# A change to a kernel

A Trainium2 kernel in raw Bass for eight cores. Each change is traced through the code before it is run; then its result is given, and at the end why.

## The inputs

From the reference program:

~~~python
kernel_name = 'mk_sandwich_d1_jaxref_4096_957ae6'
~~~

The reference program's inputs, by name, type and shape, before any split over the cores:

~~~text
L0_attn_u: float32 [4, 4096, 4096]
L0_attn_Lambda_ri: float32 [64, 2]
L0_attn_p_ri: float32 [64, 2]
L0_attn_q_ri: float32 [64, 2]
L0_attn_Vc_ri: float32 [64, 64, 2]
L0_attn_Ct_ri: float32 [1, 64, 2]
L0_attn_Bp: float32 [64, 1]
L0_attn_D: float32 [1]
L0_attn_log_step: float32 [1]
L0_ffn_gate_qweight: int32 [512, 11008]
L0_ffn_gate_scales: float32 [32, 11008]
L0_ffn_gate_qzeros: int32 [32, 1376]
L0_ffn_gate_g_idx: int32 [4096]
L0_ffn_up_qweight: int32 [512, 11008]
L0_ffn_up_scales: float32 [32, 11008]
L0_ffn_up_qzeros: int32 [32, 1376]
L0_ffn_up_g_idx: int32 [4096]
L0_ffn_down_qweight: int32 [1376, 4096]
L0_ffn_down_scales: float32 [86, 4096]
L0_ffn_down_qzeros: int32 [86, 512]
L0_ffn_down_g_idx: int32 [11008]
~~~

## The kernel

This version passes the check below. Parts that the changes do not touch are left out, as marked.

~~~python
import numpy as np
import ml_dtypes
import concourse.bass as bass
import concourse.mybir as mybir
from concourse.bass_utils import run_bass_kernel_spmd
F32 = mybir.dt.float32
BF16 = mybir.dt.bfloat16
U16 = mybir.dt.uint16
AF = mybir.ActivationFunctionType
ALU = mybir.AluOpType
P = 128
D = 4096
TOK = 2048
NT = TOK // P
INTER = 11008
NCH = INTER // P
EPS = 1e-5
NPL = 4
NG = 8
NBANK = 5
GB = [5, 6, 3, 4]
UB = [0, 1, 2, 7]
XSB = 7
NGRP = 22
RING = 4
NMG = 8
NKB = 11
TGW = 16384
UNITS = [(mg, kb) for mg in range(NMG) for kb in range(NKB)]
REM = [(0, 0), (2, 0), (0, 1), (2, 1), (1, 0), (1, 1)]
def inter_order():
    out = []
    for c in range(NCH):
        p = np.arange(P)
        if c < 80:
            kb, r = divmod(c, 8)
            s, h = divmod(r, 2)
            out.append(1024 * kb + 8 * p + 4 * h + s)
        else:
            third, nib = REM[c - 80]
            out.append(10240 + 2 * (128 * third + p) + nib)
    return np.concatenate(out)
def build_program():
    nc = bass.Bass("TRN2", target_bir_lowering=False)
    def dram_in(name, shape, dt):
        return nc.dram_tensor(name, list(shape), dt, kind="ExternalInput")
    x_h = dram_in("x", [TOK, D], F32)
# ... lines 48 to 50 left out
    tan_h = dram_in("tan", [2, 2048], F32)
    tab128_h = dram_in("tab128", [P, 544], F32)
    tab32_h = dram_in("tab32", [32, 608], F32)
    idb_h = dram_in("idb", [P, P], BF16)
    zero_h = dram_in("zero", [1, P], BF16)
    qw_h = {m: dram_in("qw" + m, [NCH, P, 1024], U16) for m in "gu"}
    sc_h = {m: dram_in("sc" + m, [NCH, D], F32) for m in "gu"}
# ... lines 58 to 64 left out
    out_h = nc.dram_tensor("out", [TOK, D], F32, kind="ExternalOutput")
    x1_h = nc.dram_tensor("x1_scr", [TOK, D], F32, kind="Internal")
    kpad_h = nc.dram_tensor("kpad_scr", [4224], BF16, kind="Internal")
    zc_h = {m: nc.dram_tensor("zc_" + m, [NCH, D], U16, kind="Internal") for m in "gu"}
    zcd_h = nc.dram_tensor("zc_d", [NCH, D], U16, kind="Internal")
    hs_h = nc.dram_tensor("h_scr", [4, P, NCH, 512], BF16, kind="Internal")
    wd_h = nc.dram_tensor("wd_scr", [NMG, P, NCH, 512], BF16, kind="Internal")
    base = (nc.sbuf_base + 31) // 32 * 32
    top = nc.sbuf_top
    def sba(name, shape, dt, at):
        nbytes = int(np.prod(shape[1:])) * mybir.dt.size(dt)
        assert at % 32 == 0 and base + at + nbytes <= top, (name, at, nbytes)
        return nc.alloc_sbuf_tensor_at(name, list(shape), dt, offset=base + at)
    def run(start, end):
        cur = [start]
        def place(name, shape, dt):
            at = (cur[0] + 31) // 32 * 32
            cur[0] = at + int(np.prod(shape[1:])) * mybir.dt.size(dt)
            assert cur[0] <= end, (name, cur[0], end)
            return sba(name, shape, dt, at)
        return place
    XT = 3936
    R0 = XT + 131072
    keep = run(0, XT)
    ident = keep("ident", [P, P], BF16)
    ssm = keep("ssm_s", [P, 12], F32)
    eps_t = keep("eps_t", [P, 1], F32)
    mv1, mv2, mv3, mv4 = (keep(f"mv{i}", [P, 2 * NT], F32) for i in (1, 2, 3, 4))
# ... lines 93 to 99 left out
    xt = sba("xt", [P, 65536], BF16, XT)
    xps = xt[:].ap[0][0]
    def xt_ap(col, dims):
        return bass.AP(xt[:].tensor, xt[:].offset + col, [[xps, P]] + dims)
    def ubf(c):
        return xt[:, 3 * TGW + c * 512 + 256:3 * TGW + c * 512 + 384]
    def uT(c):
        return xt[:, 3 * TGW + c * 512 + 384:3 * TGW + c * 512 + 512]
    pa = run(XT, XT + 32768)
    tan = pa("tan_s", [P, 2048], F32)
    dd = pa("dd", [P, 2048], F32)
# ... lines 111 to 143 left out
    toep = sba("toep", [P, D], BF16, R0)
    xb = [sba(f"xb{i}", [P, D], F32, R0 + 8192 + 16384 * i) for i in range(3)]
    yb = sba("yb", [P, D], F32, R0 + 57344)
    x1n = [sba(f"x1n{i}", [P, 1024], BF16, R0 + 73728 + 2048 * i) for i in range(2)]
# ... lines 148 to 168 left out
    xrow = [sba("xrow0", [P, D], F32, R0 + 40960), sba("xrow1", [P, D], F32, XT + 120832)]
    ring = [sba(f"ring{i}", [P, 2048], BF16, R0 + 57344 + 4096 * i) for i in range(RING)]
    pbank = [nc.psum_tensor(f"pb{i}", [P, 512], F32).__enter__() for i in range(8)]
    def pbf(i):
        return pbank[i][:].bitcast(BF16)
    def colap(t, off, dims, rows=P):
        a = t[:]
        return bass.AP(a.tensor, a.offset + off, [[a.ap[0][0], rows]] + dims)
    def twice(t, n):
        return colap(t, 0, [[0, 2], [1, n]])
    sems = {}
    for nm in ["d_par", "d_tn0", "d_tn1", "d_tn2", "d_tn3", "d_tab", "d_id", "d_z", "d_zst", "d_kp", "d_t0", "d_t1", "d_t2", "d_t3",
               "d_x00", "d_x01", "d_x10", "d_x11", "d_x20", "d_x21",
               "d_x1s0", "d_x1s1",
               "d_g0", "d_g1", "d_u0", "d_u1", "d_wl", "d_wst", "d_hst",
               "d_hl0", "d_hl1", "d_hl2", "d_hl3",
               "d_r0", "d_r1", "d_r2", "d_r3", "d_xw0", "d_xw1",
               "d_o0", "d_o1", "d_o2", "d_o3",
               "p_a", "p_u", "p_conv", "p_xs", "p_g", "p_up", "p_d",
               "v_seq", "v_a", "v_dd", "v_vec", "v_rec", "v_z", "v_s1", "v_y", "v_s2", "v_x1", "v_s3",
               "v_wg", "v_wu", "v_wd", "v_h", "v_s4", "v_f",
               "a_seq", "a_a", "a_s1", "a_un", "a_uT", "a_r2", "a_nbx", "a_x1n", "a_xt",
               "a_silu", "a_ev", "a_f"]:
        sems[nm] = nc.alloc_semaphore(name=nm)
    for q in range(NGRP):
        sems[f"d_h{q}"] = nc.alloc_semaphore(name=f"d_h{q}")
    S = type("S", (), sems)
    d_x = [[S.d_x00, S.d_x01], [S.d_x10, S.d_x11], [S.d_x20, S.d_x21]]
    d_tn = [S.d_tn0, S.d_tn1, S.d_tn2, S.d_tn3]
    d_t = [S.d_t0, S.d_t1, S.d_t2, S.d_t3]
    d_x1s = [S.d_x1s0, S.d_x1s1]
    d_w = {"g": [S.d_g0, S.d_g1], "u": [S.d_u0, S.d_u1]}
    d_hl = [S.d_hl0, S.d_hl1, S.d_hl2, S.d_hl3]
    d_r = [S.d_r0, S.d_r1, S.d_r2, S.d_r3]
# ... lines 203 to 208 left out
    def W(eng, tag, sem, val):
        if val <= 0 or seen.get((tag, sem.name), 0) >= val:
            return
        seen[(tag, sem.name)] = val
        eng.wait_ge(sem, val)
    def n_g(t, g):
        return NG * t + NG - g
    def tg_outer(m, i):
        return (m == "g" and i == 0) or (m == "u" and i == NCH - 1)
    def n_plane(m, i, s):
        if s == NPL - 1:
            return 7 * i + 7
        return 7 * i + (4 + s if tg_outer(m, i) else 1 + s)
    def n_bank(m, i, tg):
        if tg_outer(m, i) and tg < 3:
            return 7 * i + tg + 1
        return 7 * i + 4 + tg
    def n_wgrp(M, q):
        return 25 * M + (25 if q == NGRP - 1 else q + 1)
    def n_obank(M, tt):
        return 25 * M + 22 + tt
    def extra(i):
        return 1 <= i <= 6
    def units_by(i):
        return min(len(UNITS), i + 1 + min(i, 6))
    blk = nc.Block().__enter__()
    @blk.sync
    def _(sy):
        sy.dma_start(out=ssm[:], in_=sp_h.ap()).then_inc(S.d_par, 16)
        sy.dma_start(out=vct[:], in_=vct_h.ap()).then_inc(S.d_par, 16)
        sy.dma_start(out=bp[:], in_=bp_h.ap()).then_inc(S.d_par, 16)
        for p in range(4):
            sy.dma_start(out=tan[0:64, 512 * p:512 * p + 512],
                         in_=bass.AP(tan_h, 512 * p, [[0, 64], [1, 512]])
                         ).then_inc(d_tn[p], 16)
        sy.dma_start(out=tab128[:], in_=tab128_h.ap()).then_inc(S.d_tab, 16)
        sy.dma_start(out=tab32[:], in_=tab32_h.ap()).then_inc(S.d_tab, 16)
        sy.dma_start(out=ident[:], in_=idb_h.ap()).then_inc(S.d_id, 16)
        sy.dma_start(out=bass.AP(kpad_h, 0, [[P, 1], [1, P]]),
                     in_=zero_h.ap()).then_inc(S.d_kp, 16)
        def load_x(t):
            for h in range(2):
                sy.dma_start(out=xb[t % 3][:, 2048 * h:2048 * h + 2048],
                             in_=bass.AP(x_h, t * P * D + 2048 * h, [[D, P], [1, 2048]])
                             ).then_inc(d_x[t % 3][h], 16)
        load_x(0)
        for m in "gu":
            sy.dma_start(out=zs[m][:], in_=zq_h[m].ap()).then_inc(S.d_z, 16)
        sy.dma_start(out=zsd[:], in_=zqd_h.ap()).then_inc(S.d_z, 16)
        load_x(1)
        sy.wait_ge(S.v_a, 5)
        sy.dma_start(out=bass.AP(kpad_h, P, [[P, 32], [1, P]]),
                     in_=ktb[:]).then_inc(S.d_kp, 16)
        sy.wait_ge(S.d_kp, 32)
        for k in range(4):
            sy.dma_start(out=toep[:, 1024 * k:1024 * k + 1024],
                         in_=bass.AP(kpad_h, 1 + 1024 * k, [[1, P], [1, 1024]])
                         ).then_inc(d_t[k], 16)
        load_x(2)
        def store_x1(t, h):
            sy.wait_ge(S.v_x1, 4 * t + 2 * h + 2)
            sy.dma_start(out=bass.AP(x1_h, t * P * D + 2048 * h, [[D, P], [1, 2048]]),
                         in_=xb[t % 3][:, 2048 * h:2048 * h + 2048]
                         ).then_inc(d_x1s[h], 16)
        def load_w(m, i):
            W(sy, "sy", v_w[m], NPL * (i - 1))
            ds = d_w[m][i % 2]
            sy.dma_start(out=qw[m][i % 2][:],
                         in_=bass.AP(qw_h[m], i * P * 1024, [[1024, P], [1, 1024]])
                         ).then_inc(ds, 16)
            sy.dma_start(out=sc[m][i % 2][:],
                         in_=bass.AP(sc_h[m], i * D, [[512, 8], [0, 16], [1, 512]])
                         ).then_inc(ds, 16)
            sy.dma_start(out=zz[m][i % 2][:],
                         in_=bass.AP(zc_h[m], i * D, [[512, 8], [0, 16], [1, 512]])
                         ).then_inc(ds, 16)
        sy.wait_ge(S.v_z, 3)
        for m in "gu":
            sy.dma_start(out=bass.AP(zc_h[m], 0, [[32, P], [D, NCH], [1, 32]]),
                         in_=zu[m][:]).then_inc(S.d_zst, 16)
        sy.dma_start(out=bass.AP(zcd_h, 0, [[2752, P], [1, 2752]]),
                     in_=zud[:]).then_inc(S.d_zst, 16)
        for m_ in range(NT):
            store_x1(m_, 0)
            store_x1(m_, 1)
            if m_ + 3 < NT:
                for h in range(2):
                    sy.wait_ge(d_x1s[h], 16 * (m_ + 1))
                sy.wait_ge(S.a_x1n, 4 * m_ + 4)
                load_x(m_ + 3)
            if m_ == NT - 3:
                sy.wait_ge(S.d_zst, 48)
                for h in range(2):
                    sy.wait_ge(d_x1s[h], 16 * (m_ + 1))
                sy.wait_ge(S.a_x1n, 4 * m_ + 4)
                load_w("g", 0)
            if m_ == NT - 2:
                for h in range(2):
                    sy.wait_ge(d_x1s[h], 16 * (m_ + 1))
                sy.wait_ge(S.a_x1n, 4 * m_ + 4)
                load_w("u", 0)
        for h in range(2):
            sy.wait_ge(d_x1s[h], 16 * NT)
        sy.wait_ge(S.a_x1n, 4 * NT)
        def load_unit(u):
            mg, kb = UNITS[u]
            sy.dma_start(out=qd[:], in_=bass.AP(qd_h, (mg * NKB + kb) * P * 1024,
                                                [[1024, P], [1, 1024]])
                         ).then_inc(S.d_wl, 16)
            if kb < 10:
                at = 8 * kb * D + 512 * mg
                sy.dma_start(out=sd[:, 0:512],
                             in_=bass.AP(sd_h, at, [[D, 8], [0, 16], [1, 512]])
                             ).then_inc(S.d_wl, 16)
                sy.dma_start(out=zd[:, 0:512],
                             in_=bass.AP(zcd_h, at, [[D, 8], [0, 16], [1, 512]])
                             ).then_inc(S.d_wl, 16)
                return
            for k, third in enumerate((0, 2, 1)):
                at = (80 + 2 * third) * D + 512 * mg
                sy.dma_start(out=sd[:, 512 * k:512 * k + 512],
                             in_=bass.AP(sd_h, at, [[D, 2], [0, 64], [1, 512]])
                             ).then_inc(S.d_wl, 16)
                sy.dma_start(out=zd[:, 512 * k:512 * k + 512],
                             in_=bass.AP(zcd_h, at, [[D, 2], [0, 64], [1, 512]])
                             ).then_inc(S.d_wl, 16)
        def store_unit(u):
            mg, kb = UNITS[u]
            n = 8 if kb < 10 else 6
            sy.wait_ge(S.v_wd, NPL * (u + 1))
            sy.dma_start(out=bass.AP(wd_h, mg * P * NCH * 512 + 8 * kb * 512,
                                     [[NCH * 512, P], [1, 512 * n]]),
                         in_=wdo[:, 0:512 * n]).then_inc(S.d_wst, 16)
        def store_h(i):
            sy.wait_ge(S.v_h, 4 * i + 4)
            sy.dma_start(out=bass.AP(hs_h, 512 * i, [[NCH * 512, P], [P * NCH * 512, 4], [1, 512]]),
                         in_=hT[:].rearrange("p (a b) -> p a b", a=4)).then_inc(S.d_hst, 16)
        def load_ring(n):
            M, q = divmod(n, NGRP)
            if n >= RING:
                W(sy, "sy", S.p_d, n_wgrp((n - RING) // NGRP, (n - RING) % NGRP))
            wide = min(4, NCH - 4 * q) * 512
            sy.dma_start(out=ring[n % RING][:, 0:wide],
                         in_=bass.AP(wd_h, (M % NMG) * P * NCH * 512 + q * 2048,
                                     [[NCH * 512, P], [1, wide]])
                         ).then_inc(d_r[n % RING], 16)
        def load_h(b, q):
            wide = min(4, NCH - 4 * q) * 512
            sy.dma_start(out=hb[:, q * 2048:q * 2048 + wide],
                         in_=bass.AP(hs_h, b * P * NCH * 512 + q * 2048,
                                     [[NCH * 512, P], [1, wide]])
                         ).then_inc(d_h[q], 16)
# ... lines 361 to 388 left out
        for tg in range(1, 4):
# ... lines 390 to 394 left out
                load_h(b + 1, k - 7 * NGRP)
    @blk.gpsimd
    def _(g):
        for h in range(2):
            g.wait_ge(d_x1s[h], 16 * NT)
        g.wait_ge(S.p_up, 7 * NCH)
        g.wait_ge(S.v_h, 4 * NCH)
        g.wait_ge(S.d_wst, 16 * len(UNITS))
        def load_xrow(j):
            g.dma_start(out=xrow[j % 2][:], in_=bass.AP(x1_h, j * P * D, [[D, P], [1, D]])
                        ).then_inc(d_xw[j % 2], 16)
        load_xrow(0)
        load_xrow(1)
        for j in range(NT):
            for h in range(2):
                g.wait_ge(S.v_f, 2 * j + h + 1)
                g.dma_start(out=bass.AP(out_h, j * P * D + 2048 * h, [[D, P], [1, 2048]]),
                            in_=orow[j % 4][:, 2048 * h:2048 * h + 2048]
                            ).then_inc(d_o[j % 4], 16)
            if j + 2 < NT:
                load_xrow(j + 2)
        for tt in range(4):
            g.wait_ge(d_o[tt], 128)
    @blk.scalar
    def _(sc_):
# ... lines 420 to 425 left out
        sc_.activation(out=step[:], in_=ssm[:, 10:11], func=AF.Exp).then_inc(S.a_a, 1)
# ... lines 427 to 430 left out
        def norm_u(t):
            nonlocal seq
            sc_.wait_ge(S.v_s1, t + 1)
            sc_.activation(out=r1[:, t:t + 1], in_=mv1[:, 2 * t + 1:2 * t + 2], func=AF.Ln,
                           bias=eps_t[:, 0:1]).then_inc(S.a_seq, 1)
            seq += 1
            sc_.wait_ge(S.a_seq, seq)
            sc_.activation(out=r1[:, t:t + 1], in_=r1[:, t:t + 1], func=AF.Exp,
                           scale=-0.5).then_inc(S.a_seq, 1)
            seq += 1
            sc_.wait_ge(S.a_seq, seq)
            sc_.mul(b1[:, t:t + 1], nm1[:, t:t + 1], r1[:, t:t + 1]).then_inc(S.a_seq, 1)
            seq += 1
            sc_.mul(s1[:, t:t + 1], ssm[:, 11:12], r1[:, t:t + 1]).then_inc(S.a_s1, 1)
            sc_.wait_ge(S.a_seq, seq)
            W(sc_, "a", S.p_u, NG * t)
            for h in (1, 0):
                sc_.activation(out=xt_ap(3 * TGW + 383 + 8192 * h, [[512, 16], [-1, 128]]),
                               in_=xb[t % 3][:, 2048 * h:2048 * h + 2048].rearrange(
                                   "p (a b) -> p a b", a=16),
                               func=AF.Identity, scale=r1[:, t:t + 1],
                               bias=b1[:, t:t + 1]).then_inc(S.a_un, 1)
        def copy_u(t, g):
            W(sc_, "a", S.p_u, n_g(t, g))
            if t > 0:
                W(sc_, "a", S.p_conv, n_g(t - 1, g))
            sc_.activation(out=xt_ap(3 * TGW + 4 * g * 512 + 384, [[512, 4], [1, 128]]),
                           in_=pbf(5 + g % 2)[:, 0:512].rearrange("p (a b) -> p a b", a=4),
                           func=AF.Identity).then_inc(S.a_uT, 1)
        def copy_x(t, s):
            sc_.wait_ge(S.p_xs, 4 * t + s + 1)
            W(sc_, "a", S.d_zst, 48)
            if t == NT - 2:
                W(sc_, "a", S.p_u, NG * NT)
            if t == NT - 1:
                W(sc_, "a", S.p_conv, NG * NT)
            sc_.activation(out=xt_ap((t // 4) * TGW + s * 512 + (t % 4) * 128,
                                     [[2048, 8], [1, 128]]),
                           in_=pbf(XSB).rearrange("p (a b) -> p a b", a=8),
                           func=AF.Identity).then_inc(S.a_xt, 1)
        def scale_y(t):
            nonlocal seq
            sc_.wait_ge(S.v_s2, t + 1)
            sc_.activation(out=r2[:, t:t + 1], in_=mv2[:, 2 * t + 1:2 * t + 2], func=AF.Ln,
                           bias=eps_t[:, 0:1]).then_inc(S.a_seq, 1)
            seq += 1
            sc_.wait_ge(S.a_seq, seq)
            sc_.activation(out=r2[:, t:t + 1], in_=r2[:, t:t + 1], func=AF.Exp,
                           scale=-0.5).then_inc(S.a_r2, 1)
            sc_.wait_ge(S.a_r2, t + 1)
            sc_.mul(nbx[:, t:t + 1], nm2[:, t:t + 1], r2[:, t:t + 1]).then_inc(S.a_nbx, 1)
        def norm_x1(t):
            nonlocal seq
            sc_.wait_ge(S.v_s3, t + 1)
            sc_.activation(out=r3[:, t:t + 1], in_=mv3[:, 2 * t + 1:2 * t + 2], func=AF.Ln,
                           bias=eps_t[:, 0:1]).then_inc(S.a_seq, 1)
            seq += 1
            sc_.wait_ge(S.a_seq, seq)
            sc_.activation(out=r3[:, t:t + 1], in_=r3[:, t:t + 1], func=AF.Exp,
                           scale=-0.5).then_inc(S.a_seq, 1)
            seq += 1
            sc_.wait_ge(S.a_seq, seq)
            sc_.mul(b3[:, t:t + 1], nm3[:, t:t + 1], r3[:, t:t + 1]).then_inc(S.a_seq, 1)
            seq += 1
            sc_.wait_ge(S.a_seq, seq)
        def part_x1(t, q):
            W(sc_, "a", S.p_xs, 4 * t + q - 1)
            sc_.activation(out=x1n[q % 2][:], in_=xb[t % 3][:, 1024 * q:1024 * q + 1024],
                           func=AF.Identity, scale=r3[:, t:t + 1],
                           bias=b3[:, t:t + 1]).then_inc(S.a_x1n, 1)
        norm_u(0)
        for g in range(NG - 1, -1, -1):
            copy_u(0, g)
        for t in range(NT + 1):
            if t >= 1:
                scale_y(t - 1)
            if t + 1 < NT:
                norm_u(t + 1)
            more = t + 1 < NT
            if more:
                copy_u(t + 1, 7)
                copy_u(t + 1, 6)
            if t >= 1:
                norm_x1(t - 1)
                part_x1(t - 1, 0)
                part_x1(t - 1, 1)
            if more:
                copy_u(t + 1, 5)
                copy_u(t + 1, 4)
            if t >= 1:
                copy_x(t - 1, 0)
                part_x1(t - 1, 2)
            if more:
                copy_u(t + 1, 3)
            if t >= 1:
                copy_x(t - 1, 1)
                part_x1(t - 1, 3)
            if more:
                copy_u(t + 1, 2)
            if t >= 1:
                copy_x(t - 1, 2)
            if more:
                copy_u(t + 1, 1)
            if t >= 1:
                copy_x(t - 1, 3)
            if more:
                copy_u(t + 1, 0)
        for i in range(NCH):
            for tg in range(4):
                sc_.wait_ge(S.p_g, n_bank("g", i, tg))
                W(sc_, "a", S.v_h, 4 * (i - 1) + tg + 1)
                sc_.activation(out=silu[tg][:], in_=pbank[GB[tg]][:],
                               func=AF.Silu).then_inc(S.a_silu, 1)
        for b in range(4):
            for mg in range(NMG):
                M = b * NMG + mg
                banks = GB if M % 2 == 0 else UB
                for tt in range(4):
                    sc_.wait_ge(S.p_d, n_obank(M, tt))
                    if M == 0:
                        W(sc_, "a", S.p_up, 7 * NCH)
# ... lines 552 to 579 left out
    def _(v):
        seq = 0
        def self_tick(inst):
            nonlocal seq
            inst.then_inc(S.v_seq, 1)
            seq += 1
# ... lines 586 to 609 left out
        def p22(i):
            return colap(pr4[i], 0, [[2, 2], [1, 2]])
# ... lines 612 to 630 left out
        def stats_x(t):
            for h in range(2):
                v.wait_ge(d_x[t % 3][h], 16 * (t // 3 + 1))
                for k in range(4 * h, 4 * h + 4):
                    self_tick(v.bn_stats(out=st1[t % 2][:, 6 * k:6 * k + 6],
                                         in_=xb[t % 3][:, 512 * k:512 * k + 512]))
            v.wait_ge(S.v_seq, seq)
            self_tick(v.bn_aggr(out=mv1[:, 2 * t:2 * t + 2], in_=st1[t % 2][:]))
            v.wait_ge(S.v_seq, seq)
            v.tensor_scalar(out=nm1[:, t:t + 1], in0=mv1[:, 2 * t:2 * t + 1], scalar1=-1.0,
                            scalar2=None, op0=ALU.mult).then_inc(S.v_s1, 1)
# ... lines 642 to 654 left out
        def kc(k):
            return colap(kk, k, [[8, 32]])
# ... lines 657 to 726 left out
        def stats_y(t):
            v.wait_ge(S.v_seq, seq)
            self_tick(v.bn_aggr(out=mv2[:, 2 * t:2 * t + 2], in_=st2[t % 2][:]))
            v.wait_ge(S.v_seq, seq)
            v.tensor_scalar(out=nm2[:, t:t + 1], in0=mv2[:, 2 * t:2 * t + 1], scalar1=-1.0,
                            scalar2=None, op0=ALU.mult).then_inc(S.v_s2, 1)
# ... lines 733 to 749 left out
        def take_y(t):
            v.wait_ge(S.a_s1, t + 1)
            for g in range(NG - 1, -1, -1):
                n = n_g(t, g)
                cut = yb[:, 512 * g:512 * g + 512]
                v.wait_ge(S.p_conv, n)
                v.scalar_tensor_tensor(out=cut, in0=xb[t % 3][:, 512 * g:512 * g + 512],
                                       scalar=s1[:, t:t + 1],
                                       in1=pbank[(n - 1) % NBANK][:],
                                       op0=ALU.mult, op1=ALU.add).then_inc(S.v_y, 1)
                v.wait_ge(S.v_y, n)
                self_tick(v.bn_stats(out=st2[t % 2][:, 6 * g:6 * g + 6], in_=cut))
        def pair(t, at=0):
            return t[:, at:at + 1024].rearrange("p (a b) -> p a b", a=2)
        def unpack(out, src, s):
            self_tick(v.tensor_scalar(out=out, in0=src, scalar1=4 * s, scalar2=15,
                                      op0=ALU.logical_shift_right, op1=ALU.bitwise_and))
# ... lines 767 to 825 left out
        def make_h(i):
            if i > 0:
                v.wait_ge(S.d_hst, 16 * i)
            for tg in range(4):
                v.wait_ge(S.a_silu, 4 * i + tg + 1)
                v.wait_ge(S.p_up, n_bank("u", i, tg))
                v.tensor_tensor(out=hT[:, 512 * tg:512 * tg + 512], in0=silu[tg][:],
                                in1=pbank[UB[tg]][:], op=ALU.mult).then_inc(S.v_h, 1)
# ... lines 834 to 857 left out
        for b in range(4):
            for mg in range(NMG):
                M = b * NMG + mg
# ... lines 861 to 881 left out
    def _(te):
# ... lines 883 to 887 left out
        for p in range(4):
            te.wait_ge(S.v_rec, p + 1)
            for l0 in range(4 * p, 4 * p + 4):
                o = pbank[0][:, 16 * l0:16 * l0 + 16]
                te.matmul(o, rr[:, P * l0:P * l0 + P], vr2[:], start=True, stop=False)
                inst = te.matmul(o, dr[:, P * l0:P * l0 + P], vd2[:], start=False, stop=True)
        inst.then_inc(S.p_a, 1)
        te.wait_ge(S.d_tab, 32)
        te.wait_ge(S.v_a, 3)
        te.matmul(pbank[2][0:32, 0:256], aa[0][:], tab128[:, 32:288], start=True, stop=False)
        te.matmul(pbank[2][0:32, 0:256], aa[1][:], tab128[:, 288:544], start=False,
                  stop=True).then_inc(S.p_a, 1)
        te.wait_ge(S.v_a, 4)
        for k, gk in enumerate((0, 1, 2, 2)):
            inst = te.matmul(pbank[3][0:32, 0:P], tab32[:, 32 * gk:32 * gk + 32],
                             m12[:, P * k:P * k + P], start=(k == 0), stop=(k == 3))
        inst.then_inc(S.p_a, 1)
        te.wait_ge(S.d_id, 16)
        def turn_u(t, g):
            W(te, "p", S.a_un, 2 * t + (1 if g >= 4 else 2))
            W(te, "p", S.a_uT, n_g(t, g) - 2)
            for k in range(4):
                inst = te.transpose(pbf(5 + g % 2)[:, P * k:P * k + P], ubf(4 * g + k), ident[:])
            inst.then_inc(S.p_u, 1)
        def turn_x(t, s):
            W(te, "p", S.a_x1n, 4 * t + s + 1)
            W(te, "p", S.a_xt, 4 * t + s)
            for k in range(8):
                at = 4 * (k % 2) + k // 2
                inst = te.transpose(pbf(XSB)[:, P * k:P * k + P],
                                    x1n[s % 2][:, at:at + 1017:8], ident[:])
            inst.then_inc(S.p_xs, 1)
        def conv(t, g):
            n = n_g(t, g)
            bank = pbank[(n - 1) % NBANK]
            W(te, "p", S.v_y, n - NBANK)
            for c in range(4 * g - 1, -1, -1):
                W(te, "p", S.a_uT, n_g(t, c // 4))
                for k in range((4 * g - c + 3) // 8 + 1):
                    W(te, "p", d_t[k], 16)
                te.matmul(bank[:], uT(c), toep[:, P * (4 * g - c):P * (4 * g - c) + 512],
                          start=(c == 4 * g - 1), stop=False)
            for k in range(4):
                W(te, "p", S.a_uT, n_g(t, g))
                inst = te.matmul(bank[:, P * k:512], uT(4 * g + k), toep[:, 0:512 - P * k],
                                 start=(g == 0 and k == 0), stop=(k == 3))
            inst.then_inc(S.p_conv, 1)
        for g in range(NG - 1, -1, -1):
            turn_u(0, g)
        for t in range(NT):
            more = t + 1 < NT
            conv(t, 7)
            conv(t, 6)
            if more:
                turn_u(t + 1, 7)
            conv(t, 5)
            if more:
                turn_u(t + 1, 6)
            conv(t, 4)
            if more:
                turn_u(t + 1, 5)
            for g in (3, 2, 1, 0):
                conv(t, g)
                if more and g > 0:
                    turn_u(t + 1, g + 1)
                if t >= 1 and g > 0:
                    turn_x(t - 1, 3 - g)
            if more:
                turn_u(t + 1, 1)
            if t >= 1:
                turn_x(t - 1, 3)
            if more:
                turn_u(t + 1, 0)
        def mm(m, i, s, c, tg):
            bank = pbank[(GB if m == "g" else UB)[tg]]
            return te.matmul(bank[:], wt[m][:, P * c:P * c + P],
                             xt[:, TGW * tg + 512 * c:TGW * tg + 512 * c + 512],
                             start=(c == 0), stop=(c == 31))
        def product(m, i):
            free, gone = (S.a_silu, 4 * (i - 1)) if m == "g" else (S.v_h, 4 * (i - 1))
            for c in range(32):
                W(te, "p", v_w[m], NPL * i + c // 8 + 1)
                for tg in range(4):
                    if c == 0 and i > 0:
                        W(te, "p", free, gone + tg + 1)
                    inst = mm(m, i, c // 8, c, tg)
                    if c == 31 or (c % 8 == 7 and tg == 3):
                        inst.then_inc(p_c[m], 1)
        def product_by_bank(m, i, tg):
            if i > 0:
                W(te, "p", S.a_silu if m == "g" else S.v_h, 4 * (i - 1) + tg + 1)
            for c in range(32):
                W(te, "p", v_w[m], NPL * i + c // 8 + 1)
                inst = mm(m, i, c // 8, c, tg)
                if c == 31 or (c % 8 == 7 and tg == 3):
                    inst.then_inc(p_c[m], 1)
        te.wait_ge(S.v_y, NG * NT)
        for tg in range(3):
            te.wait_ge(S.a_xt, 16 * tg + 16)
            product_by_bank("g", 0, tg)
        for s in range(4):
            turn_x(NT - 1, s)
        te.wait_ge(S.a_xt, 64)
        product_by_bank("g", 0, 3)
        product("u", 0)
        for i in range(1, NCH):
            product("g", i)
            if i < NCH - 1:
                product("u", i)
        for tg in range(4):
            product_by_bank("u", NCH - 1, tg)
        n = 0
        for b in range(4):
            for mg in range(NMG):
                M = b * NMG + mg
# ... lines 1003 to 1046 left out
    at = 2 * np.pi * (l0[:, None] * j1[None, :]) / 4096
# ... lines 1048 to 1050 left out
_NC_CACHE = {}
def layout_gate(qweight, scales, qzeros, order):
    q = np.ascontiguousarray(qweight[:, order]).view(np.uint16)
    q = q.reshape(4, P, NCH, P, 2).transpose(2, 1, 4, 0, 3)
    s = scales[:, order].reshape(4, 8, NCH, P).transpose(2, 1, 0, 3)
    main = np.ascontiguousarray(qzeros[:, 0:1280]).view(np.uint16)
    main = main.reshape(4, 8, 10, 4, 32, 2).transpose(1, 0, 3, 2, 5, 4).reshape(P, 20, 32)
    tail = np.ascontiguousarray(qzeros[:, 1280:1376]).view(np.uint8)
    tail = tail.reshape(4, 8, 3, 4, 32).transpose(1, 0, 3, 2, 4).reshape(P, 3, 32)
    tail = tail[:, [0, 2, 1], :].astype(np.uint16)
    z = np.concatenate([main, tail], axis=1)
    return (np.ascontiguousarray(q).reshape(NCH, P, 1024),
            np.ascontiguousarray(s).reshape(NCH, D), np.ascontiguousarray(z).reshape(P, 736))
def layout_down(qweight, qzeros):
    main = np.ascontiguousarray(qweight[0:1280]).view(np.uint16)
    main = main.reshape(10, P, NMG, 512, 2).transpose(2, 0, 1, 4, 3)
    tail = np.ascontiguousarray(qweight[1280:1376]).view(np.uint8).reshape(96, D, 4)
    tail = np.ascontiguousarray(tail.transpose(0, 2, 1)).reshape(3, P, NMG, 512)
    low = np.ascontiguousarray(np.stack([tail[0], tail[1]], axis=-1)).view(np.uint16)[..., 0]
    high = tail[2].astype(np.uint16)
    tail = np.stack([low, high], axis=2).transpose(1, 0, 2, 3)[:, None]
    q = np.concatenate([main, tail], axis=1)
    z = np.ascontiguousarray(qzeros).view(np.uint16)
    return np.ascontiguousarray(q).reshape(NMG, NKB, P, 1024), z.reshape(P, 688)
def kernel(**inputs):
# ... lines 1076 to 1081 left out
    def arr(name, dt, shape):
        return np.ascontiguousarray(np.asarray(inputs[name]).reshape(shape), dt)
# ... lines 1084 to 1096 left out
    order = inter_order()
    base = {"ssm": ssm, "vct": vct, "bp": arr("L0_attn_Bp", np.float32, (64, 1)),
            "tan": tan, "tab128": tab128, "tab32": tab32,
            "idb": np.eye(P).astype(ml_dtypes.bfloat16),
            "zero": np.zeros((1, P), ml_dtypes.bfloat16)}
    for m, name in (("g", "gate"), ("u", "up")):
        q, s, z = layout_gate(arr(f"L0_ffn_{name}_qweight", np.int32, (512, INTER)),
# ... lines 1104 to 1114 left out
    return np.concatenate(outs, axis=0).reshape(4, 4096, 4096)
~~~

## The check

Each version is built for the chip and then run in the instruction-level simulator with its race detector on. The run must end, and the outputs must be finite and agree with the reference within bounds. A version can fail by a data race, a semaphore race, a deadlock, NaN or inf, wrong values, a read of memory that it has not written, or a refusal by the build. The simulator fills memory that was never written with NaN and refuses most reads of bytes that still belong to an earlier tile.

## Change 1, to the kernel above

~~~diff
--- before.py
+++ after.py
@@ -17,10 +17,11 @@
 EPS = 1e-5
 NPL = 4
 NG = 8
-NBANK = 5
+NBANK = 8
 GB = [5, 6, 3, 4]
 UB = [0, 1, 2, 7]
-XSB = 7
+PIECE = [(24, 32), (16, 24), (8, 16), (4, 8), (0, 4)]
+PIECE_OF = [next(p for p, (lo, hi) in enumerate(PIECE) if lo <= c < hi) for c in range(32)]
 NGRP = 22
 RING = 4
 NMG = 8
@@ -51,7 +52,6 @@
     tan_h = dram_in("tan", [2, 2048], F32)
     tab128_h = dram_in("tab128", [P, 544], F32)
     tab32_h = dram_in("tab32", [32, 608], F32)
-    idb_h = dram_in("idb", [P, P], BF16)
     zero_h = dram_in("zero", [1, P], BF16)
     qw_h = {m: dram_in("qw" + m, [NCH, P, 1024], U16) for m in "gu"}
     sc_h = {m: dram_in("sc" + m, [NCH, D], F32) for m in "gu"}
@@ -86,7 +86,6 @@
     XT = 3936
     R0 = XT + 131072
     keep = run(0, XT)
-    ident = keep("ident", [P, P], BF16)
     ssm = keep("ssm_s", [P, 12], F32)
     eps_t = keep("eps_t", [P, 1], F32)
     mv1, mv2, mv3, mv4 = (keep(f"mv{i}", [P, 2 * NT], F32) for i in (1, 2, 3, 4))
@@ -101,10 +100,13 @@
     xps = xt[:].ap[0][0]
     def xt_ap(col, dims):
         return bass.AP(xt[:].tensor, xt[:].offset + col, [[xps, P]] + dims)
-    def ubf(c):
-        return xt[:, 3 * TGW + c * 512 + 256:3 * TGW + c * 512 + 384]
+    UB0, UT0 = 3 * TGW + 2 * D, 3 * TGW + 3 * D
     def uT(c):
-        return xt[:, 3 * TGW + c * 512 + 384:3 * TGW + c * 512 + 512]
+        return xt[:, UT0 + P * c:UT0 + P * c + P]
+    def x1T(tg, c):
+        if tg < 3:
+            return xt[:, TGW * tg + 512 * c:TGW * tg + 512 * c + 512]
+        return xt_ap(3 * TGW + P * c, [[D, 4], [1, P]])
     pa = run(XT, XT + 32768)
     tan = pa("tan_s", [P, 2048], F32)
     dd = pa("dd", [P, 2048], F32)
@@ -169,25 +171,24 @@
     xrow = [sba("xrow0", [P, D], F32, R0 + 40960), sba("xrow1", [P, D], F32, XT + 120832)]
     ring = [sba(f"ring{i}", [P, 2048], BF16, R0 + 57344 + 4096 * i) for i in range(RING)]
     pbank = [nc.psum_tensor(f"pb{i}", [P, 512], F32).__enter__() for i in range(8)]
-    def pbf(i):
-        return pbank[i][:].bitcast(BF16)
     def colap(t, off, dims, rows=P):
         a = t[:]
         return bass.AP(a.tensor, a.offset + off, [[a.ap[0][0], rows]] + dims)
     def twice(t, n):
         return colap(t, 0, [[0, 2], [1, n]])
     sems = {}
-    for nm in ["d_par", "d_tn0", "d_tn1", "d_tn2", "d_tn3", "d_tab", "d_id", "d_z", "d_zst", "d_kp", "d_t0", "d_t1", "d_t2", "d_t3",
+    for nm in ["d_par", "d_tn0", "d_tn1", "d_tn2", "d_tn3", "d_tab", "d_z", "d_zst", "d_kp", "d_t0", "d_t1", "d_t2", "d_t3",
                "d_x00", "d_x01", "d_x10", "d_x11", "d_x20", "d_x21",
                "d_x1s0", "d_x1s1",
                "d_g0", "d_g1", "d_u0", "d_u1", "d_wl", "d_wst", "d_hst",
                "d_hl0", "d_hl1", "d_hl2", "d_hl3",
                "d_r0", "d_r1", "d_r2", "d_r3", "d_xw0", "d_xw1",
                "d_o0", "d_o1", "d_o2", "d_o3",
-               "p_a", "p_u", "p_conv", "p_xs", "p_g", "p_up", "p_d",
+               "d_ut0", "d_ut1", "d_ut2", "d_ut3", "d_ut4", "d_xt0", "d_xt1", "d_xt2", "d_xt3",
+               "p_a", "p_conv", "p_g", "p_up", "p_d",
                "v_seq", "v_a", "v_dd", "v_vec", "v_rec", "v_z", "v_s1", "v_y", "v_s2", "v_x1", "v_s3",
                "v_wg", "v_wu", "v_wd", "v_h", "v_s4", "v_f",
-               "a_seq", "a_a", "a_s1", "a_un", "a_uT", "a_r2", "a_nbx", "a_x1n", "a_xt",
+               "a_seq", "a_a", "a_s1", "a_un", "a_r2", "a_nbx", "a_x1n",
                "a_silu", "a_ev", "a_f"]:
         sems[nm] = nc.alloc_semaphore(name=nm)
     for q in range(NGRP):
@@ -196,6 +197,8 @@
     d_x = [[S.d_x00, S.d_x01], [S.d_x10, S.d_x11], [S.d_x20, S.d_x21]]
     d_tn = [S.d_tn0, S.d_tn1, S.d_tn2, S.d_tn3]
     d_t = [S.d_t0, S.d_t1, S.d_t2, S.d_t3]
+    d_ut = [S.d_ut0, S.d_ut1, S.d_ut2, S.d_ut3, S.d_ut4]
+    d_xt = [S.d_xt0, S.d_xt1, S.d_xt2, S.d_xt3]
     d_x1s = [S.d_x1s0, S.d_x1s1]
     d_w = {"g": [S.d_g0, S.d_g1], "u": [S.d_u0, S.d_u1]}
     d_hl = [S.d_hl0, S.d_hl1, S.d_hl2, S.d_hl3]
@@ -243,19 +246,20 @@
                          ).then_inc(d_tn[p], 16)
         sy.dma_start(out=tab128[:], in_=tab128_h.ap()).then_inc(S.d_tab, 16)
         sy.dma_start(out=tab32[:], in_=tab32_h.ap()).then_inc(S.d_tab, 16)
-        sy.dma_start(out=ident[:], in_=idb_h.ap()).then_inc(S.d_id, 16)
         sy.dma_start(out=bass.AP(kpad_h, 0, [[P, 1], [1, P]]),
                      in_=zero_h.ap()).then_inc(S.d_kp, 16)
-        def load_x(t):
-            for h in range(2):
-                sy.dma_start(out=xb[t % 3][:, 2048 * h:2048 * h + 2048],
-                             in_=bass.AP(x_h, t * P * D + 2048 * h, [[D, P], [1, 2048]])
-                             ).then_inc(d_x[t % 3][h], 16)
-        load_x(0)
         for m in "gu":
             sy.dma_start(out=zs[m][:], in_=zq_h[m].ap()).then_inc(S.d_z, 16)
         sy.dma_start(out=zsd[:], in_=zqd_h.ap()).then_inc(S.d_z, 16)
-        load_x(1)
+        def turn_u(t, p):
+            lo, hi = PIECE[p]
+            W(sy, "sy", S.a_un, 2 * t + (1 if lo >= 16 else 2))
+            W(sy, "sy", S.p_conv, n_g(t - 1, lo // 4))
+            sy.dma_start(out=xt_ap(UT0 + P * lo, [[P, hi - lo], [1, P]]),
+                         in_=xt[:, UB0 + P * lo:UB0 + P * hi],
+                         transpose=True).then_inc(d_ut[p], 16)
+        for p in range(5):
+            turn_u(0, p)
         sy.wait_ge(S.v_a, 5)
         sy.dma_start(out=bass.AP(kpad_h, P, [[P, 32], [1, P]]),
                      in_=ktb[:]).then_inc(S.d_kp, 16)
@@ -264,12 +268,21 @@
             sy.dma_start(out=toep[:, 1024 * k:1024 * k + 1024],
                          in_=bass.AP(kpad_h, 1 + 1024 * k, [[1, P], [1, 1024]])
                          ).then_inc(d_t[k], 16)
-        load_x(2)
-        def store_x1(t, h):
-            sy.wait_ge(S.v_x1, 4 * t + 2 * h + 2)
-            sy.dma_start(out=bass.AP(x1_h, t * P * D + 2048 * h, [[D, P], [1, 2048]]),
-                         in_=xb[t % 3][:, 2048 * h:2048 * h + 2048]
-                         ).then_inc(d_x1s[h], 16)
+        def turn_x(t, q):
+            sy.wait_ge(S.a_x1n, 4 * t + q + 1)
+            W(sy, "sy", S.d_zst, 48)
+            if t == NT - 2:
+                for p in range(5):
+                    W(sy, "sy", d_ut[p], 16 * NT)
+            if t == NT - 1:
+                W(sy, "sy", S.p_conv, NG * NT)
+            if t < 12:
+                to = xt_ap((t // 4) * TGW + q * 512 + (t % 4) * P, [[2048, 8], [1, P]])
+            else:
+                to = xt_ap(3 * TGW + (t % 4) * D + q * P, [[512, 8], [1, P]])
+            sy.dma_start(out=to,
+                         in_=x1n[q % 2][:].rearrange("p (a b) -> p a b", a=8),
+                         transpose=True).then_inc(d_xt[q], 16)
         def load_w(m, i):
             W(sy, "sy", v_w[m], NPL * (i - 1))
             ds = d_w[m][i % 2]
@@ -288,25 +301,29 @@
                          in_=zu[m][:]).then_inc(S.d_zst, 16)
         sy.dma_start(out=bass.AP(zcd_h, 0, [[2752, P], [1, 2752]]),
                      in_=zud[:]).then_inc(S.d_zst, 16)
-        for m_ in range(NT):
-            store_x1(m_, 0)
-            store_x1(m_, 1)
-            if m_ + 3 < NT:
+        for t in range(NT):
+            if t == NT - 1:
                 for h in range(2):
-                    sy.wait_ge(d_x1s[h], 16 * (m_ + 1))
-                sy.wait_ge(S.a_x1n, 4 * m_ + 4)
-                load_x(m_ + 3)
-            if m_ == NT - 3:
-                sy.wait_ge(S.d_zst, 48)
-                for h in range(2):
-                    sy.wait_ge(d_x1s[h], 16 * (m_ + 1))
-                sy.wait_ge(S.a_x1n, 4 * m_ + 4)
+                    sy.wait_ge(d_x1s[h], 16 * (NT - 2))
                 load_w("g", 0)
-            if m_ == NT - 2:
-                for h in range(2):
-                    sy.wait_ge(d_x1s[h], 16 * (m_ + 1))
-                sy.wait_ge(S.a_x1n, 4 * m_ + 4)
-                load_w("u", 0)
+            if t >= 1:
+                turn_x(t - 1, 0)
+                turn_x(t - 1, 1)
+            if t + 1 < NT:
+                turn_u(t + 1, 0)
+                turn_u(t + 1, 1)
+            if t >= 1:
+                turn_x(t - 1, 2)
+                turn_x(t - 1, 3)
+            if t + 1 < NT:
+                turn_u(t + 1, 2)
+                turn_u(t + 1, 3)
+                turn_u(t + 1, 4)
+        for q in range(4):
+            turn_x(NT - 1, q)
+        for h in range(2):
+            sy.wait_ge(d_x1s[h], 16 * (NT - 1))
+        load_w("u", 0)
         for h in range(2):
             sy.wait_ge(d_x1s[h], 16 * NT)
         sy.wait_ge(S.a_x1n, 4 * NT)
@@ -395,6 +412,30 @@
                 load_h(b + 1, k - 7 * NGRP)
     @blk.gpsimd
     def _(g):
+        def load_x(t):
+            for h in range(2):
+                g.dma_start(out=xb[t % 3][:, 2048 * h:2048 * h + 2048],
+                            in_=bass.AP(x_h, t * P * D + 2048 * h, [[D, P], [1, 2048]])
+                            ).then_inc(d_x[t % 3][h], 16)
+        def store_x1(t, h):
+            g.wait_ge(S.v_x1, 4 * t + 2 * h + 2)
+            g.dma_start(out=bass.AP(x1_h, t * P * D + 2048 * h, [[D, P], [1, 2048]]),
+                        in_=xb[t % 3][:, 2048 * h:2048 * h + 2048]
+                        ).then_inc(d_x1s[h], 16)
+        g.wait_ge(d_tn[3], 32)
+        load_x(0)
+        load_x(1)
+        for t in range(NT):
+            if t == 0:
+                g.wait_ge(d_t[3], 16)
+                load_x(2)
+            store_x1(t, 0)
+            store_x1(t, 1)
+            if t + 3 < NT:
+                for h in range(2):
+                    g.wait_ge(d_x1s[h], 16 * (t + 1))
+                g.wait_ge(S.a_x1n, 4 * t + 4)
+                load_x(t + 3)
         for h in range(2):
             g.wait_ge(d_x1s[h], 16 * NT)
         g.wait_ge(S.p_up, 7 * NCH)
@@ -443,31 +484,14 @@
             seq += 1
             sc_.mul(s1[:, t:t + 1], ssm[:, 11:12], r1[:, t:t + 1]).then_inc(S.a_s1, 1)
             sc_.wait_ge(S.a_seq, seq)
-            W(sc_, "a", S.p_u, NG * t)
+            for p in range(5):
+                W(sc_, "a", d_ut[p], 16 * t)
             for h in (1, 0):
-                sc_.activation(out=xt_ap(3 * TGW + 383 + 8192 * h, [[512, 16], [-1, 128]]),
+                sc_.activation(out=xt_ap(UB0 + P - 1 + 2048 * h, [[P, 16], [-1, P]]),
                                in_=xb[t % 3][:, 2048 * h:2048 * h + 2048].rearrange(
                                    "p (a b) -> p a b", a=16),
                                func=AF.Identity, scale=r1[:, t:t + 1],
                                bias=b1[:, t:t + 1]).then_inc(S.a_un, 1)
-        def copy_u(t, g):
-            W(sc_, "a", S.p_u, n_g(t, g))
-            if t > 0:
-                W(sc_, "a", S.p_conv, n_g(t - 1, g))
-            sc_.activation(out=xt_ap(3 * TGW + 4 * g * 512 + 384, [[512, 4], [1, 128]]),
-                           in_=pbf(5 + g % 2)[:, 0:512].rearrange("p (a b) -> p a b", a=4),
-                           func=AF.Identity).then_inc(S.a_uT, 1)
-        def copy_x(t, s):
-            sc_.wait_ge(S.p_xs, 4 * t + s + 1)
-            W(sc_, "a", S.d_zst, 48)
-            if t == NT - 2:
-                W(sc_, "a", S.p_u, NG * NT)
-            if t == NT - 1:
-                W(sc_, "a", S.p_conv, NG * NT)
-            sc_.activation(out=xt_ap((t // 4) * TGW + s * 512 + (t % 4) * 128,
-                                     [[2048, 8], [1, 128]]),
-                           in_=pbf(XSB).rearrange("p (a b) -> p a b", a=8),
-                           func=AF.Identity).then_inc(S.a_xt, 1)
         def scale_y(t):
             nonlocal seq
             sc_.wait_ge(S.v_s2, t + 1)
@@ -494,47 +518,25 @@
             seq += 1
             sc_.wait_ge(S.a_seq, seq)
         def part_x1(t, q):
-            W(sc_, "a", S.p_xs, 4 * t + q - 1)
-            sc_.activation(out=x1n[q % 2][:], in_=xb[t % 3][:, 1024 * q:1024 * q + 1024],
+            if q < 2:
+                W(sc_, "a", d_xt[q + 2], 16 * t)
+            else:
+                W(sc_, "a", d_xt[q - 2], 16 * (t + 1))
+            sc_.activation(out=colap(x1n[q % 2], 0, [[1, P], [P, 2], [2 * P, 4]]),
+                           in_=xb[t % 3][:, 1024 * q:1024 * q + 1024].rearrange(
+                               "p (a k s) -> p a k s", k=2, s=4),
                            func=AF.Identity, scale=r3[:, t:t + 1],
                            bias=b3[:, t:t + 1]).then_inc(S.a_x1n, 1)
         norm_u(0)
-        for g in range(NG - 1, -1, -1):
-            copy_u(0, g)
         for t in range(NT + 1):
             if t >= 1:
                 scale_y(t - 1)
             if t + 1 < NT:
                 norm_u(t + 1)
-            more = t + 1 < NT
-            if more:
-                copy_u(t + 1, 7)
-                copy_u(t + 1, 6)
             if t >= 1:
                 norm_x1(t - 1)
-                part_x1(t - 1, 0)
-                part_x1(t - 1, 1)
-            if more:
-                copy_u(t + 1, 5)
-                copy_u(t + 1, 4)
-            if t >= 1:
-                copy_x(t - 1, 0)
-                part_x1(t - 1, 2)
-            if more:
-                copy_u(t + 1, 3)
-            if t >= 1:
-                copy_x(t - 1, 1)
-                part_x1(t - 1, 3)
-            if more:
-                copy_u(t + 1, 2)
-            if t >= 1:
-                copy_x(t - 1, 2)
-            if more:
-                copy_u(t + 1, 1)
-            if t >= 1:
-                copy_x(t - 1, 3)
-            if more:
-                copy_u(t + 1, 0)
+                for q in range(4):
+                    part_x1(t - 1, q)
         for i in range(NCH):
             for tg in range(4):
                 sc_.wait_ge(S.p_g, n_bank("g", i, tg))
@@ -902,66 +904,34 @@
             inst = te.matmul(pbank[3][0:32, 0:P], tab32[:, 32 * gk:32 * gk + 32],
                              m12[:, P * k:P * k + P], start=(k == 0), stop=(k == 3))
         inst.then_inc(S.p_a, 1)
-        te.wait_ge(S.d_id, 16)
-        def turn_u(t, g):
-            W(te, "p", S.a_un, 2 * t + (1 if g >= 4 else 2))
-            W(te, "p", S.a_uT, n_g(t, g) - 2)
-            for k in range(4):
-                inst = te.transpose(pbf(5 + g % 2)[:, P * k:P * k + P], ubf(4 * g + k), ident[:])
-            inst.then_inc(S.p_u, 1)
-        def turn_x(t, s):
-            W(te, "p", S.a_x1n, 4 * t + s + 1)
-            W(te, "p", S.a_xt, 4 * t + s)
-            for k in range(8):
-                at = 4 * (k % 2) + k // 2
-                inst = te.transpose(pbf(XSB)[:, P * k:P * k + P],
-                                    x1n[s % 2][:, at:at + 1017:8], ident[:])
-            inst.then_inc(S.p_xs, 1)
         def conv(t, g):
             n = n_g(t, g)
             bank = pbank[(n - 1) % NBANK]
             W(te, "p", S.v_y, n - NBANK)
-            for c in range(4 * g - 1, -1, -1):
-                W(te, "p", S.a_uT, n_g(t, c // 4))
+            full = [c for c in range(4 * g - 1, -1, -1) if c >= 4 or g == 1]
+            last = [c for c in range(3, -1, -1) if g > 1]
+            def whole(c, start=False, stop=False):
+                W(te, "p", d_ut[PIECE_OF[c]], 16 * (t + 1))
                 for k in range((4 * g - c + 3) // 8 + 1):
                     W(te, "p", d_t[k], 16)
-                te.matmul(bank[:], uT(c), toep[:, P * (4 * g - c):P * (4 * g - c) + 512],
-                          start=(c == 4 * g - 1), stop=False)
+                return te.matmul(bank[:], uT(c), toep[:, P * (4 * g - c):P * (4 * g - c) + 512],
+                                 start=start, stop=stop)
+            for c in full:
+                whole(c, start=(c == 4 * g - 1))
             for k in range(4):
-                W(te, "p", S.a_uT, n_g(t, g))
+                W(te, "p", d_ut[PIECE_OF[4 * g + k]], 16 * (t + 1))
                 inst = te.matmul(bank[:, P * k:512], uT(4 * g + k), toep[:, 0:512 - P * k],
-                                 start=(g == 0 and k == 0), stop=(k == 3))
+                                 start=(g == 0 and k == 0), stop=(k == 3 and not last))
+            for c in last:
+                inst = whole(c, stop=(c == 0))
             inst.then_inc(S.p_conv, 1)
-        for g in range(NG - 1, -1, -1):
-            turn_u(0, g)
         for t in range(NT):
-            more = t + 1 < NT
-            conv(t, 7)
-            conv(t, 6)
-            if more:
-                turn_u(t + 1, 7)
-            conv(t, 5)
-            if more:
-                turn_u(t + 1, 6)
-            conv(t, 4)
-            if more:
-                turn_u(t + 1, 5)
-            for g in (3, 2, 1, 0):
+            for g in range(NG - 1, -1, -1):
                 conv(t, g)
-                if more and g > 0:
-                    turn_u(t + 1, g + 1)
-                if t >= 1 and g > 0:
-                    turn_x(t - 1, 3 - g)
-            if more:
-                turn_u(t + 1, 1)
-            if t >= 1:
-                turn_x(t - 1, 3)
-            if more:
-                turn_u(t + 1, 0)
         def mm(m, i, s, c, tg):
             bank = pbank[(GB if m == "g" else UB)[tg]]
             return te.matmul(bank[:], wt[m][:, P * c:P * c + P],
-                             xt[:, TGW * tg + 512 * c:TGW * tg + 512 * c + 512],
+                             x1T(tg, c),
                              start=(c == 0), stop=(c == 31))
         def product(m, i):
             free, gone = (S.a_silu, 4 * (i - 1)) if m == "g" else (S.v_h, 4 * (i - 1))
@@ -982,13 +952,10 @@
                 if c == 31 or (c % 8 == 7 and tg == 3):
                     inst.then_inc(p_c[m], 1)
         te.wait_ge(S.v_y, NG * NT)
-        for tg in range(3):
-            te.wait_ge(S.a_xt, 16 * tg + 16)
+        for tg in range(4):
+            for q in range(4):
+                te.wait_ge(d_xt[q], 64 * tg + 64)
             product_by_bank("g", 0, tg)
-        for s in range(4):
-            turn_x(NT - 1, s)
-        te.wait_ge(S.a_xt, 64)
-        product_by_bank("g", 0, 3)
         product("u", 0)
         for i in range(1, NCH):
             product("g", i)
@@ -1097,7 +1064,6 @@
     order = inter_order()
     base = {"ssm": ssm, "vct": vct, "bp": arr("L0_attn_Bp", np.float32, (64, 1)),
             "tan": tan, "tab128": tab128, "tab32": tab32,
-            "idb": np.eye(P).astype(ml_dtypes.bfloat16),
             "zero": np.zeros((1, P), ml_dtypes.bfloat16)}
     for m, name in (("g", "gate"), ("u", "up")):
         q, s, z = layout_gate(arr(f"L0_ffn_{name}_qweight", np.int32, (512, INTER)),
~~~

### Trace

1. The diff, in order.
 - NBANK 5→8, so conv uses all eight PSUM banks; XSB is dropped; PIECE and PIECE_OF are added.
 - ident, idb and d_id go; the bytes after ident in `keep` shift down 256 per partition.
 - xt layout: UB0 = 3*TGW+8192, UT0 = 3*TGW+12288; x1T reads token group 3 as [[D,4],[1,P]].
 - Semaphores: p_u, p_xs, a_uT, a_xt out; d_ut0..4 and d_xt0..3 in.
 - sync: x loads and x1 stores move to gpsimd; turn_u and turn_x become DMA transposes; load_w("g",0) and load_w("u",0) move.
 - scalar: norm_u writes the new UB0; copy_u and copy_x go; part_x1 permutes its output.
 - tensor: transposes go; conv is reordered; gate products wait on d_xt.

2. Deadlock at the start. sync runs the parameter loads, then turn_u(0,0), which waits a_un>=1. That needs norm_u(0), v_s1, stats_x(0) and d_x[0]. load_x(0) now sits on gpsimd behind `g.wait_ge(d_tn[3], 32)`. sync prints one increment of d_tn[p], for partitions 0:64; the other 16 would come from partitions 64:128 on another queue. Lines 420 to 425 of the scalar block are left out and are the natural place. Only half of tan is loaded by sync, and tan is [P,2048], so a second load per piece is implied. The wait of 32 agrees with that.

3. Next, does stats_x(0) come before or after the tables in vector order? In the old order kpad needed v_a>=5, and sync's load_x(0) came before it, but nothing waited on a_un before the kpad store. Now turn_u(0,0..4) stand before `sy.wait_ge(S.v_a, 5)`. The vector engine's tables must not need a later sync item: toep is used only by conv, v_z needs d_z, which is issued earlier. If vector ran the tables (to v_a 5) first and stats_x(0) after, a_un follows without sync. If stats_x came first, that also works. Scalar: norm_u(0) follows its table work. No cycle appears.

4. Does xt's u area collide with the tables' scratch? `pa` covers XT to XT+32768 bytes, that is columns 0..16383, token group 0. UB0 starts at column 57344, byte 114688 of xt. The old u columns lay in 3*TGW = 49152 to 65535, so the new span lies inside the old one. Other scratch runs in lines 111 to 143 are not printed; zs, zu and similar may lie in token groups 1 and 2, guarded by d_zst before x1T writes. The old norm_u(0) already wrote across group 3 at h=1 from offset 49152+256 on, so group 3 was free of unordered scratch.

5. xrow1 sits at XT+120832, 16 KiB, inside group 3: loaded after p_up is full, as before.

6. turn_u operands. Source is [128 partitions, P*(hi-lo)] bf16 in SBUF; destination is [P, hi-lo, P]. A 2-D source of 1024 columns transposed into a [partition, block, 128] output gives, per block, block.T: out[j, c, p] = in[p, 128c+j]. Destination dims are written [[xps,P],[P,hi-lo],[1,P]]. But the printed code is `xt_ap(UT0 + P * lo, [[P, hi - lo], [1, P]])`, and xt_ap prepends [xps,P]; the shape is [128, n, 128]. The source shape is [128, 128n], rank 2. turn_x instead gives a source of rank 3, [128, 8, 128], with a destination [128, 8, 128]. The two calls differ in source rank, which is a question of how the builder reads shapes.

7. Tested as semantics: for a 2-D source [128, 1024] the full transpose is [1024, 128]; a 3-D output [128, n, 128] holds it when the row index is c*128+j, the usual folding. For turn_x the source [p, a, b] with a=8 is flattened to [128, 1024] if the builder reverses to (b, a, p): out[b, a, p] has shape [128, 8, 128], and a reversal of [p,a,b] gives exactly that. Under reversal, out[b,a,p] = in[p, 128a+b].
 For turn_u, whether folded as row = c*128+j or row = j*n+c differs. With row = j*n+c the output out[j,c,p] = in[p, j*n+c], which would interleave columns. norm_u writes natural order reversed per 128 block: cell UB0+127+128a-b gets x[128a+b]. That suits block folding only.

8. The x1n layout tests the same question. part_x1 writes `colap(x1n, 0, [[1,P],[P,2],[2P,4]])` against in (a,k,s): a of 128, k of 2, s of 4. Element x[8a+4k+s] goes to column a + 128k + 256s. Block index k+2s, row a. Old turn_x: block kk takes start at = 4*(kk%2)+kk//2, columns at+8a, so kk%2 = k and kk//2 = s: block kk = k+2s. The match is exact under per-block transposition. Both calls need the block reading; turn_x spells it out with a 3-D source, turn_u leaves it to the 2-D source. The Trainium skill does not say how the operands' ranks pair. A 16-row xbar tile handles 2-byte data, with partition dim 128, a multiple of 16, and 32-byte alignment: XT=3936 is 123*32, base is rounded to 32, and columns are multiples of 128. SBUF destination holds.

9. Two transposing streams: every transpose is on sync, one stream. The Trainium skill's DMA page states corruption only across streams, so this closes.

10. a_un ordering. norm_u writes h=1 first (chunks 16..31): piece 0 (24..32) and 1 (16..24) wait 2t+1, others 2t+2. W is deduplicated by tag "sy" and rising values. The rewrite of UB0 waits d_ut[p]>=16t for all five. For t=1 that is 16, all transposes of trip 0. Closed.

11. uT rewrite: turn_u(t,p) waits p_conv >= n_g(t-1, lo//4). For lo=24: g=6, n=8(t-1)+2. Chunks 24..31 are read by conv 7 and conv 6 only, since conv g reads c<4g+4. lo=16: g=4, n=+4, conv 7..4. lo=8: g=2; lo=4: g=1; lo=0: g=0, all. Closed. In conv, `last` runs c=3..0 after the diagonal for g>1; for g=1 full holds c 3..0 with start at c=3; for g=2 full is c=7..4, start at 7; g=0 starts at k=0 over the whole bank.

12. PSUM. conv n uses bank (n-1)%8 and waits v_y >= n-8. take_y reads pbank[(n-1) % NBANK], same constant. Table banks 0, 2, 3 are now joined by others: conv n=1..8 writes banks 0..7; NBANK=5 already wrote 0,2,3 after the tables. Table reads finish before toep, since ktb and v_a>=5 precede d_t. Banks 1 and 4 through 7 have no printed table use.

13. Semaphore d_ut[p]: one DMA per t per piece. Can t+1 be in flight with t? turn_u(t+1,p) waits a_un past 2(t+1), and norm_u(t+1) waited d_ut 16(t+1). Closed. d_xt[q]: turn_x(t+1,q) waits a_x1n 4(t+1)+q+1, whose part_x1(t+1,q) for q<2 waited d_xt[q+2]>=16(t+1), not d_xt[q] at t+1. But part_x1(t,q+2) earlier waited d_xt[q]>=16(t+1), and scalar is in order. For q>=2, part(t+1,q-2) waited d_xt[q]. Closed. x1n buffer reuse follows the same waits.

14. Cycle check in the sync loop. At t: turn_x(t-1,0..1) need part_x1(t-1), after norm_u(t+1) on scalar, which waits d_ut for t, issued in trip t-1. take_y(t-1) needs conv(t-1), d_ut at t-1. norm_u(t+1) needs x(t+1), loaded by gpsimd after x1 store t-2 and a_x1n 4(t-2)+4, which needs d_xt of t-2, issued in trip t-1. Part(t-1,2) needs d_xt[0] for t-1, just issued. No cycle. At t=0, turn_u(1,*) precede nothing blocking; x(1) is loaded early; v_z>=3 waits before the loop and the vector gives it.

15. Group 3 destinations: t=12 writes 3*TGW..+4095, t=13 the next 4096, both below UB0. t=14 writes UB0, after all d_ut reach 256. t=15 writes UT0 after p_conv 128. x1T reads [[D,4],[1,P]] at P*c; c = 4*block+q gives q*P+512*block. Matches.

16. load_w at t=15 waits x1s 16*14: stores of t=0..13, freeing xb[13%3=1]. a_x1n for t=13 is not stated, but sync's turn_x(13,3) in trip 14 waited a_x1n 56. load_w("u",0) waits x1s 240 and turn_x(15,3) waited a_x1n 64. d_zst 48 was waited in turn_x. The weight buffers are unprinted, but the old timing freed xb[1] and xb[2], the same slots.

17. gpsimd load_x(2) waits d_t[3]; load_x(0) follows d_tn only, where the old order had none. The d_x waits (16 per slot use) still match. Gate wait 64*tg+64 = 16*4 transposes per group, ordered.

18. Weighed: no ordering fault found. The riskiest access is turn_u's folding of a 2-D source; its only support is the [128, n, 128] destination, whose per-block reading is the natural one. Forecast: pass, with build refusal or wrong values from that call next.

Verdict before the run: it passes the check (chance of passing: 66 in 100).

### Result

The version failed with a semaphore race.

~~~text
SemaphoreRace: Pool (I-3483) increments semaphore 119:d_x1s0 from 224 to 240 and is not ordered after SP (I-487)'s wait for it >= 224, which can be met by Pool (I-3479) (incremented it to 224) and also by this update: on hardware the wait may pass after either.
~~~

## Trying a fix

SP's wait for `d_x1s[0]` >= 224 is `16 * (NT - 2)`, before `load_w("g", 0)`: it counts the stores of tiles 0 to 13. Pool's I-3479 is the store of tile 13, I-3483 that of tile 14. The change moved the stores to Pool but left these waits on SP. Pool waits for a store's count only under `if t + 3 < NT`, last at t = 12, so tiles 13, 14 and 15 can be in flight together. Nothing orders 240 after 224 or after SP's wait. The wait for `16 * (NT - 1)` before `load_w("u", 0)` has the same slip against tile 15, and `d_x1s[1]` has both. Each increment must follow the counted ones. Waiting after every tile's pair on Pool, the issuing queue, supplies that for both waits and both halves.

~~~diff
--- before.py
+++ after.py
@@ -432,7 +432,7 @@
             store_x1(t, 0)
             store_x1(t, 1)
+            for h in range(2):
+                g.wait_ge(d_x1s[h], 16 * (t + 1))
             if t + 3 < NT:
-                for h in range(2):
-                    g.wait_ge(d_x1s[h], 16 * (t + 1))
                 g.wait_ge(S.a_x1n, 4 * t + 4)
                 load_x(t + 3)
~~~

Tile 14's stores now follow Pool's waits for 224 on both halves, and tile 15's follow those for 240, so neither of SP's waits has an unordered increment. Pool waits only for DMAs it has already issued, so no cycle arises, and the buffers do not change. What remains is a fault the race hid: a placement in left-out lines, the last transposes' destinations, or wrong values from `turn_u`'s two-dimensional source. Chance of passing: 82 in 100.

The patched version passed the check.

The run confirms that waiting on Pool after every tile's pair clears the reported race; no second fault showed, and the patched version was not run on a chip. It cures the fault. It gives up the overlap of the last three tiles' stores, and holds each half for both halves of the tile before. A wait in `store_x1` for that half's previous count would hold less. The repair of the wait for 240 was not tested alone. Two sentences above need a limit. Pool also waits for 256 on both halves after its loop, which is too late to order these stores. An increment need not follow the counted ones if it is ordered after SP's wait instead.

## Why change 1 failed

An increment that a wait does not count is safe when ordered after that wait or after the increments it counts. The Trainium skill's DMA page gives the ground: a later DMA's early completions can fill the count. Issue and wait both on sync supplied the order before. On a chip `load_w("g", 0)` could overwrite an `xb[1]` still being stored; that overlap is inferred, the addresses not printed.

The trace in hindsight. Step 16 went wrong: "load_w at t=15 waits x1s 16*14: stores of t=0..13, freeing xb[13%3=1]". It read the count as naming stores and assumed that no later store could add to it. Step 13 asked the right question, "Can t+1 be in flight with t?", of `d_ut`, and treated `d_xt` likewise, but never `d_x1s`, whose producer and waiter had just been put on different engines.

In the passing kernel sync, at `m_ == NT - 3`, waited for the count of 14 tiles before it reached `store_x1(14, 0)`, so the order came from sync's own program. Step 16's "the old timing" covers which slots are free, not this order.

Step 18's "no ordering fault found" falls with this. Step 4 also credits offset 49152+256 to h=1; in the old `383 + 8192 * h` that offset belongs to h=0. Its conclusion stands. Step 5 places `xrow1` inside group 3, but its 16384 bytes from XT+120832 run 6144 bytes past the end of `xt`, into R0; the change leaves its address alone. The doubt in steps 6 to 8 over `turn_u` was not a fault: the patched version keeps that call and passes.

To carry over. When DMA issue moves to another engine while a wait on its completion semaphore stays behind, check for each intermediate count whether the next DMA on that semaphore can be issued before the wait passes and before the counted DMAs have landed, especially in the last trips, where a guard drops the issuer's own wait.
